# A change to a kernel

A Trainium2 kernel in raw Bass. Each change is traced through the code before it is run; then its result is given, and at the end why.

## The inputs

The reference program's inputs, by name, type and shape:

~~~text
x: float32 [32, 128, 128]
cond_1024: float32 [32, 128]
L0_cond_W: float32 [128, 256]
L0_cond_b: float32 [128]
L0_cond_alpha: float32 [128]
L0_attn_Wq: float32 [128, 128]
L0_attn_bq: float32 [128]
L0_attn_Wk: float32 [128, 128]
L0_attn_bk: float32 [128]
L0_attn_Wv: float32 [128, 128]
L0_attn_bv: float32 [128]
L0_attn_Wo: float32 [128, 128]
L0_attn_bo: float32 [128]
L0_attn_rel_k_emb: float32 [257, 8]
L0_attn_rel_v_emb: float32 [257, 8]
L0_cond2_Wx: float32 [128, 128]
L0_cond2_Wh: float32 [128, 128]
L0_cond2_b: float32 [128]
L0_ffn_router_w: float32 [8, 128]
L0_ffn_expert_w1: float32 [8, 512, 128]
L0_ffn_expert_b1: float32 [8, 512]
L0_ffn_expert_w2: float32 [8, 128, 512]
L0_ffn_expert_b2: float32 [8, 128]
~~~

## The kernel

This version passes the check below. Parts that the changes do not touch are left out, as marked.

~~~python
from contextlib import ExitStack
import concourse.bass as bass
from concourse import mybir
F32 = mybir.dt.float32
BF16 = mybir.dt.bfloat16
F16 = mybir.dt.float16
U32 = mybir.dt.uint32
I32 = mybir.dt.int32
ALU = mybir.AluOpType
ACT = mybir.ActivationFunctionType
AX = mybir.AxisListType
P = 128
B = 32
T = 128
D = 128
H = 16
DH = D // H
QUAD = 4
NHG = H // QUAD
BANK = 512
E = 8
FF = 512
FC = FF // P
TC = BANK // B
NCH = T // TC
JT = BANK // P
GB = 8
# ... lines 28 to 33 left out
MT = NT + 1
REL = 2 * T - 1
NP = 3
KS = NP * NP * DH
def build(nc, a):
    with ExitStack() as ctx:
        def sb(name, shape, dt=F32):
            return ctx.enter_context(nc.sbuf_tensor(name, shape, dt))
        def sem(name):
            return ctx.enter_context(nc.semaphore(name))
        s2_dram = nc.dram_tensor("s2_scratch", (H * B, T, T), F32).ap()
        w2_dram = nc.dram_tensor("w2_scratch", (T * DH, H * B), F32).ap()
        qtb_dram = nc.dram_tensor("qtb_scratch", (NCH, NP, DH * H, BANK), BF16).ap()
# ... lines 47 to 50 left out
        xT = sb("xT", [P, T, B])
        wz, wh = sb("wz", [P, D]), sb("wh", [P, D])
        wq, wk, wv, wo = (sb(n, [P, D]) for n in ("wq", "wk", "wv", "wo"))
        wx2, wh2 = sb("wx2", [P, D]), sb("wh2", [P, D])
        cols = sb("cols", [P, 6])
        bv_bc = sb("bv_bc", [P, D])
        leak = sb("leak", [P, 1])
        hs = sb("hs", [P, T, B])
        OT1 = hs[:].rearrange("p t b -> p (t b)").rearrange("p (b t) -> p b t", t=T)
        att = ctx.enter_context(ExitStack())
        def sba(name, shape, dt=F32):
            return att.enter_context(nc.sbuf_tensor(name, shape, dt))
        VW = NP * (DH + 1)
        V27 = sba("V27", [P, B, H, NP, DH + 1], BF16)
        relv27 = sba("relv27", [P, T, NP, DH + 1], BF16)
# ... lines 66 to 73 stand in the diff
        relkS = sbs("relkS", [KS, REL], BF16)
        relv = sbs("relv", [P, T, DH])
        qf = sbs("qf", [P, B, TC])
        kf = sbs("kf", [P, B, TC])
        qp = [sbs(f"qp{i}", [P, NP, BANK], BF16) for i in range(2)]
        qfull = sbs("qfull", [P, NP, B, T], BF16)
        kfull = sbs("kfull", [P, NP, B, T], BF16)
        QS2 = [sbs(f"QS2_{i}", [KS, H, BANK], BF16) for i in range(2)]
        SETS = TC // 4
# ... lines 83 to 91 stand in the diff
        s_rkw = sem("relative_key_parts_written")
        s_rks = sem("relative_key_stack_loaded")
        s_att_in = sem("attention_weights_loaded")
# ... lines 95 to 103 stand in the diff
        s_kps = sem("key_sums_ready")
        s_qf = sem("queries_copied")
        s_kf = sem("keys_copied")
        s_pc = sem("parts_chain")
        s_qp = sem("query_parts_ready")
        s_kp = sem("key_parts_ready")
        s_qw = [sem(f"query_parts_written{i}") for i in range(2)]
        s_qs = [sem(f"query_stack_loaded{i}") for i in range(2)]
        s_s2 = sem("relative_scores_ready")
        s_s2c = sem("relative_scores_copied")
        s_s2w = [sem(f"relative_scores_written{i}") for i in range(SETS)]
        s_full = sem("full_parts_written")
        s_vps = sem("value_sums_ready")
        s_vf = sem("values_copied")
# ... lines 118 to 155 stand in the diff
                for dst, src in ((wq[:], a["wq"]), (wk[:], a["wk"]), (wv[:], a["wv"]), (wo[:], a["wo"]),
                                 (wx2[:], a["wx2"]), (wh2[:], a["wh2"]),
                                 (ident[:], a["ident"]), (bv_bc[:], a["bv"].partition_broadcast(P))):
                    sp.dma_start(dst, src).then_inc(s_att_in, 16)
                sp.wait_ge(s_rkp, 1)
                for n in range(NP):
# ... lines 162 to 364 stand in the diff
                    link(pool.tensor_copy(parts[1], rest))
                    last(pool.tensor_tensor(parts[2], rest, parts[1], ALU.subtract))
                n_rel = [0]
                def rel_link(op):
                    n_rel[0] += 1
                    op.then_inc(s_rel, 1)
                    pool.wait_ge(s_rel, n_rel[0])
                pool.wait_ge(s_rel_in, 32)
                split([rkp[:, n, :] for n in range(NP)], rk, rel_link, lambda op: op.then_inc(s_rkp, 1))
                for t9 in (V27[:].rearrange("p b h n d -> p (b h) n d"), relv27[:]):
                    pool.memset(t9[:, :, 0, DH:], 1.0)
# ... lines 376 to 407 stand in the diff
                return st4.enter_context(nc.sbuf_tensor(name, shape, dt))
            HH = H // 2
            NU = 2 * GB
            RING = 4
            LEAD = 3
            PAIRS = GB // 2
            PSCALE = 1024.0
            PTh = sb4("PTh", [P, P, T], F16)
            PTl = sb4("PTl", [P, P, T], F16)
            pf = [sb4(f"pf{i}", [P, BANK]) for i in range(2)]
            QS = [sb4(f"QS{i}", [KS, H, 2 * T], BF16) for i in range(2)]
            KSt = [sb4(f"KS{i}", [KS, H, 2 * T], BF16) for i in range(2)]
# ... lines 420 to 422 left out
            wsum = [sb4(f"wsum{i}", [P, H, DH + 1]) for i in range(2)]
# ... lines 424 to 453 left out
            with nc.Block() as block:
                @block.sync
                def _(sp):
# ... lines 457 to 465 left out
                    with sp.Fori(0, 2) as gp:
                        with sp.Fori(0, 2) as gm:
                            g = gp * 2 + gm
                            for u in range(NU):
                                if u % 4 == 0:
                                    sp.wait_ge(s_s1, g * NU + (u - 4 + PRIME))
                                    sp.sem_inc(s_spass, 1)
                                    load_stacks(g, u // 4)
                                sp.wait_ge(s_add, g * NU + u + 1)
                                sp.sem_inc(s_spass, 1)
                                half = u % 2
                                src = s2_in[:, bass.ds(gm * GB + u // 2, 1), half * HH:(half + 1) * HH,
# ... lines 478 to 505 left out
                def _(pe):
# ... lines 507 to 509 left out
                    def content_scores(g, u):
                        bl, half = u // 2, u % 2
                        if u % 4 == 0:
                            p = bl // 2
                            pe.wait_ge(s_qks[p % 2], (g * (PAIRS // 2) + p // 2 + 1) * (32 * NP))
                        pe.wait_ge(s_add, g * NU + u - 1 + RING)
                        x = slice(bl % 2 * T, (bl % 2 + 1) * T)
                        for h in range(HH):
                            mm = pe.matmul(ps[2 * (u % 2) + h // 4][:, h % 4 * T:(h % 4 + 1) * T],
                                           QS[bl // 2 % 2][:, half * HH + h, x],
                                           KSt[bl // 2 % 2][:, half * HH + h, x], start=True, stop=True)
                        mm.then_inc(s_s1, 1)
                    def group(g, last):
                        pe.wait_ge(s_w2n, g * NQC + 1)
                        for s in range(NU + 4):
# ... lines 525 to 528 left out
                            if s < NU:
                                pe.wait_ge(s_exp, g * NU + s + 1)
                                for x in range(2):
# ... lines 532 to 535 left out
                                    for j in range(4):
                                        mm = pe.transpose(ps[4 + x][:, j * T:(j + 1) * T],
                                                          sc[s % RING][:, 4 * x + j, :], ident[:])
                                    mm.then_inc(s_tr, 1)
                            if 3 <= s < NU + 2 and s % 2:
# ... lines 541 to 546 left out
                                for h in range(H):
                                    for part in (PTh, PTl):
                                        mm = pe.matmul(ps[6][:, h * VW:(h + 1) * VW], part[:, bl * H + h, :],
# ... lines 550 to 552 left out
                                mm.then_inc(s_w1, 1)
# ... lines 554 to 559 left out
                        for c in range(NQC + 2):
                            if c < NQC:
# ... lines 562 to 571 left out
                                mm.then_inc(s_w2, 1)
# ... lines 573 to 587 left out
                def _(dve):
# ... lines 589 to 592 left out
                    def normalise(s_chain, links, bank, n, summed, rec, out, ready):
                        parts = ps[bank][:, 0:n * VW].rearrange("p (n x d) -> p n d x", x=NP, d=DH + 1)
                        dve.tensor_reduce(summed[:], parts, AX.X, ALU.add).then_inc(s_chain, 1)
                        dve.wait_ge(s_chain, links + 1)
                        dve.reciprocal(rec[:].unsqueeze(2), summed[:, :, DH:]).then_inc(s_chain, 1)
                        dve.wait_ge(s_chain, links + 2)
                        dve.tensor_tensor(out[:], summed[:, :, 0:DH], rec[:].unsqueeze(2).broadcast_to([P, n, DH]),
                                          ALU.mult).then_inc(ready, 1)
                    def scores(g, u):
                        r = u % RING
                        dve.wait_ge(s_s1, g * NU + u + 1 + PRIME)
                        dve.wait_ge(s_s2l[r], (g * (NU // RING) + u // RING + 1) * 16)
                        dve.wait_ge(s_tr, (g * NU + u + 1) * 2)
                        for x in range(2):
                            op = dve.tensor_tensor(sc[r][:, 4 * x:4 * x + 4, :],
                                                   ps[2 * (u % 2) + x][:].rearrange("p (h k) -> p h k", k=T),
                                                   s2t[r][:, 4 * x:4 * x + 4, :], ALU.add)
                        op.then_inc(s_add, 1)
                        dve.wait_ge(s_add, g * NU + u + 1 + RING)
                        dve.tensor_reduce(mx[r][:], sc[r][:], AX.X, ALU.max).then_inc(s_max, 1)
                    def group(g, last):
                        for s in range(NU + 3):
# ... lines 615 to 624 left out
                            if s < NU:
                                rows = slice(s * HH, s * HH + 4)
                                dve.wait_ge(s_pth, (g * NU + s) * 2 + 1)
                                dve.scalar_tensor_tensor(out=PTl[:, rows, :].rearrange("p h q -> p (h q)"),
                                                         in0=ps[4][:], scalar=PSCALE,
                                                         in1=PTh[:, rows, :].rearrange("p h q -> p (h q)"),
                                                         op0=ALU.mult, op1=ALU.subtract).then_inc(s_ptl, 1)
# ... lines 632 to 644 left out
                def _(act):
# ... lines 646 to 650 left out
                    def numerators(g, u):
                        act.wait_ge(s_sub, g * NU + u + 1)
                        act.activation(sc[u % RING][:], sc[u % RING][:], ACT.Exp, scale=DH ** -0.5).then_inc(s_exp, 1)
# ... lines 654 to 748 left out
        mult = sb("mult", [P, MT])
# ... lines 750 to 816 left out
        with nc.Block() as block:
# ... lines 818 to 846 left out
                def step(i, r, scan_on, route_on):
                    m = i * 2 + r
                    o = 1 - r
                    if not scan_on:
                        pe.wait_ge(s_h2, T + 1)
                    if isinstance(m, int) and m == 1:
                        pe.wait_ge(s_rin, 144)
                        pe.wait_ge(s_init, 1)
                    for j in range(TC):
                        if scan_on:
                            t = m * TC + j
                            pe.matmul(ps[j % 2][:, 0:B], wx2[:], xT[:, bass.ds(t, 1), :], start=True, stop=False)
                            pe.wait_ge(s_h2, t + 1)
                            pe.matmul(ps[j % 2][:, 0:B], wh2[:], before(r, j), start=False, stop=True)\
                              .then_inc(s_r, 1)
                        if not route_on:
                            continue
                        c = m - 1
                        if 2 <= j < 2 + JT:
                            k = j - 2
                            if k == 0:
                                pe.wait_ge(s_slot, c + 1)
                            tile = h2[o][:].rearrange("p t b -> p (t b)")[:, k * P:(k + 1) * P]
                            mm = pe.matmul(ps[2][:, k * E:(k + 1) * E], tile, rwT[:], start=True, stop=True)
                            if k == JT - 1:
                                mm.then_inc(s_lg, 1)
                            mm = pe.transpose(ps[3][:, k * P:(k + 1) * P], tile, ident[:])
                            if k == JT - 1:
                                mm.then_inc(s_rt, 1)
                        if j == 10:
                            pe.wait_ge(s_sel, c + 1)
                            chosen = both[:].rearrange("p j e -> p (j e)")
                            pe.matmul(ps[4][:, 0:JT * E], upper[:], chosen, start=True, stop=True)
                            pe.matmul(ps[4][:, JT * E:2 * JT * E], ones[:], chosen, start=True, stop=True)\
                              .then_inc(s_pos, 1)
# ... lines 882 to 887 left out
                def step(i, r, scan_on, route_on):
                    m = i * 2 + r
                    for j in range(TC):
                        if scan_on:
                            t = m * TC + j
                            act.wait_ge(s_r, t + 1)
                            act.activation(h2[r][:, j, :], ps[j % 2][:, 0:B], ACT.Tanh,
                                           bias=cols[:, 5:6]).then_inc(s_h2, 1)
                        if route_on and j == 9:
                            act.wait_ge(s_ea, m)
                            act.activation(ex[:], lg[:], ACT.Exp).then_inc(s_eb, 1)
# ... lines 899 to 906 left out
                def step(i, r, scan_on, route_on):
                    if not route_on:
                        return
                    m = i * 2 + r
                    c = m - 1
                    o = 1 - r
                    pool.wait_ge(s_slot, c + 2)
                    pool.sem_inc(s_rpass, 1)
                    for k in range(2 * JT):
                        pool.indirect_dma_start(xg_dram, bass.IndirectOffsetOnAxis(slotu[o][:, k:k + 1], 0),
                                                rows[o][:, k, :], None).then_inc(s_sc, 16)
                    pool.wait_ge(s_sc, (c + 1) * (16 * 2 * JT))
                    pool.sem_inc(s_scd, 1)
                steps2(pool, step)
            @block.vector
            def _(dve):
# ... lines 923 to 927 left out
                def step(i, r, scan_on, route_on):
# ... lines 929 to 934 left out
                    def link(op):
                        k[0] += 1
                        op.then_inc(s_v, 1)
                        dve.wait_ge(s_v, c * VLINKS + k[0])
# ... lines 939 to 955 left out
                    dve.tensor_tensor(both[:], sel[:, 0], sel[:, 1], ALU.add).then_inc(s_sel, 1)
# ... lines 957 to 981 left out
                    dve.tensor_reduce(slotf[:], exs[:], AX.X, ALU.add).then_inc(s_slotf, 1)
# ... lines 983 to 1011 left out
        xt = [sb(f"xt{i}", [P, P]) for i in range(2)]
# ... lines 1013 to 1037 left out
        with nc.Block() as block:
            @block.sync
            def _(sp):
                def load(i, k, reused):
# ... lines 1042 to 1045 left out
                    sp.dma_start(xr[k][:], xg_dram[bass.ds(first, P), :]).then_inc(s_xr[k], 16)
# ... lines 1047 to 1052 left out
            def _(pe):
                pe.sem_inc(s_up, 2)
                pe.sem_inc(s_dn, 2)
                def turn(i, k, s):
                    pe.wait_ge(s_xr[k % RX], i * 16 + 16)
                    pe.wait_ge(s_xt, s + 1)
                    pe.transpose(ps[k % 2][:, 0:P], xr[k % RX][:, 0:D], ident[:]).then_inc(s_tx, 1)
                def up(k, s):
# ... lines 1061 to 1063 left out
                    for f in range(FC):
                        mm = pe.matmul(ps[2 + k % 2][:, f * P:(f + 1) * P], w1b[k % 2][:, f * P:(f + 1) * P], xt[k % 2][:],
                                       start=True, stop=True)
                    mm.then_inc(s_up, 1)
# ... lines 1068 to 1070 left out
                def step(i, k, s, has_next, has_second):
                    if has_second:
                        turn(i + (k + 2) // RX, k + 2, s + 2)
                    if has_next:
                        up(k + 1, s + 1)
                    pe.wait_ge(s_hid, s + 3)
                    pe.wait_ge(s_w2r, s + 1)
                    pe.wait_ge(s_yr, s + 1)
                    for f in range(FC):
                        mm = pe.matmul(ps[4 + k % 2][:, 0:D], hid[k % 2][:, f, :], w2b[k % 2][:, f * D:(f + 1) * D],
                                       start=(f == 0), stop=(f == FC - 1))
                    mm.then_inc(s_dn, 1)
                over_tiles(pe, step)
            @block.scalar
            def _(act):
                act.sem_inc(s_hid, 2)
                def gelu(k, s):
                    act.wait_ge(s_up, s + 3)
                    act.wait_ge(s_dn, s + 1)
                    for f in range(FC):
                        op = act.activation(hid[k % 2][:, f, :], ps[2 + k % 2][:, f * P:(f + 1) * P], ACT.Gelu,
                                            bias=w1b[k % 2][:, FF + f:FF + f + 1])
                    op.then_inc(s_hid, 1)
                def weights(k, s):
# ... lines 1095 to 1097 left out
                    act.activation(w1b[k % 2][:].unsqueeze(1), w1a[:, bass.ds(e, 1), :], ACT.Copy).then_inc(s_w1, 1)
# ... lines 1099 to 1102 left out
                def step(i, k, s, has_next, has_second):
                    if has_second:
                        weights(k, s + 2)
                    if has_next:
                        gelu(k + 1, s + 1)
# ... lines 1108 to 1110 left out
                def step(i, k, s, has_next, has_second):
                    pool.wait_ge(s_yr, s + 3)
                    pool.sem_inc(s_tpass, 1)
                    pool.indirect_dma_start(yg_dram, bass.IndirectOffsetOnAxis(xr[k][:, D:].bitcast(U32), 0),
                                            yr[k][:], None).then_inc(s_ys[k], 16)
# ... lines 1116 to 1119 left out
            def _(dve):
                dve.sem_inc(s_xt, 2)
                dve.sem_inc(s_yr, 2)
                def columns(k, s):
                    dve.wait_ge(s_tx, s + 1)
                    dve.wait_ge(s_up, s + 1)
                    dve.tensor_copy(xt[k % 2][:], ps[k % 2][:, 0:P]).then_inc(s_xt, 1)
# ... lines 1127 to 1135 left out
                def step(i, k, s, has_next, has_second):
                    if has_second:
                        columns(k, s + 2)
                    if has_next:
                        weights(k + 1, s + 1)
                    dve.wait_ge(s_dn, s + 3)
                    if not (isinstance(i, int) and i == 0):
                        dve.wait_ge(s_ys[k], i * 16)
                    dve.wait_ge(s_w2r, s + 1)
                    dve.tensor_tensor(yr[k][:], ps[4 + k % 2][:, 0:D], w2b[k % 2][:, FC * D:], ALU.add).then_inc(s_yr, 1)
# ... lines 1146 to 1152 left out
        with nc.Block() as block:
# ... lines 1154 to 1183 left out
            def _(act):
                with act.Fori(0, NCH // 2) as i:
                    for r in range(2):
# ... lines 1187 to 1189 left out
                        act.dma_start(a["out"].rearrange("(c j p) d -> c p j d", j=JT, p=P)[bass.ds(c, 1)]
                                      .rearrange("c p j d -> (c p) j d"), x1r[:, bass.ds(c * JT, JT), :])\
                           .then_inc(s_out[r], 16)
                for r in range(2):
                    act.wait_ge(s_out[r], 16 * (NCH // 2))
def kernel(x, cond_1024, L0_cond_W, L0_cond_b, L0_cond_alpha, L0_attn_Wq, L0_attn_bq, L0_attn_Wk, L0_attn_bk,
           L0_attn_Wv, L0_attn_bv, L0_attn_Wo, L0_attn_bo, L0_attn_rel_k_emb, L0_attn_rel_v_emb,
           L0_cond2_Wx, L0_cond2_Wh, L0_cond2_b, L0_ffn_router_w, L0_ffn_expert_w1, L0_ffn_expert_b1,
           L0_ffn_expert_w2, L0_ffn_expert_b2):
    import numpy as np
    import concourse.bacc as bacc
# ... lines 1201 to 1208 stand in the diff
        "wx2": f(L0_cond2_Wx), "wh2": f(L0_cond2_Wh),
        "cols": np.stack([f(v) for v in (L0_cond_b, L0_cond_alpha, f(L0_attn_bq)[dh], f(L0_attn_bk)[dh], L0_attn_bo,
                                         L0_cond2_b)], axis=1),
        "bv": f(L0_attn_bv),
        "relk": f(L0_attn_rel_k_emb)[REL:0:-1].T,
        "relv": f(L0_attn_rel_v_emb)[REL:0:-1],
        "ident": np.eye(P, dtype=np.float32),
        "w1T": f(L0_ffn_expert_w1).transpose(2, 0, 1),
        "w2T": f(L0_ffn_expert_w2).reshape(E, D, FC, P).transpose(3, 0, 2, 1),
# ... lines 1218 to 1220 left out
        "iota": np.arange(E, dtype=np.float32),
        "upper": np.triu(np.ones((P, P), np.float32), 1),
        "ebase": np.arange(E, dtype=np.float32) * CAP,
        "mult": np.arange(MT, dtype=np.float32) * P,
# ... lines 1225 to 1238 left out
~~~

## The check

Each version is built for the chip and then run in the instruction-level simulator with its race detector on. The run must end, and the outputs must be finite and agree with the reference within bounds. A version can fail by a data race, a semaphore race, a deadlock, NaN or inf, wrong values, a read of memory that it has not written, or a refusal by the build. The simulator fills memory that was never written with NaN and refuses most reads of bytes that still belong to an earlier tile.

## Change 1, to the kernel above

~~~diff
--- before.py
+++ after.py
@@ -66,8 +66,8 @@
         scan = ctx.enter_context(ExitStack())
         def sbs(name, shape, dt=F32):
             return scan.enter_context(nc.sbuf_tensor(name, shape, dt))
-        x0 = sbs("x0", [P, TC, B, 2])
-        h1 = [sbs(f"h1_{i}", [P, TC, B]) for i in range(2)]
+        h0 = sbs("h0", [P, B])
+        xz = [sbs(f"xz{i}", [P, TC, B, 2]) for i in range(2)]
         gl = sbs("gl", [P, B, 2])
         pre = sbs("pre", [P, B, 2])
         rkp = sbs("rkp", [DH, NP, REL], BF16)
@@ -83,9 +83,12 @@
         stage = [sbs(f"s2stage{i}", [P, NHG, 4, T]) for i in range(SETS)]
         rk = stage[0][0:DH].rearrange("p g q k -> p (g q k)")[:, 0:REL]
         vf = [relv[:, i * 4 * H:(i + 1) * 4 * H, :] for i in range(2)] \
-            + [x0[:, 0:TC // 2].rearrange("p t b x -> p (t b x)").rearrange("p (h d) -> p h d", d=DH)]
+            + [xz[0][:, 0:TC // 2].rearrange("p t b x -> p (t b x)").rearrange("p (h d) -> p h d", d=DH)]
         ps = [ctx.enter_context(nc.psum_tensor(f"bank{i}", [P, BANK], F32)) for i in range(8)]
         s_scan_in = sem("scan_inputs_loaded")
+        s_x = sem("inputs_loaded")
+        s_xz = [sem(f"paired_inputs_loaded{i}") for i in range(2)]
+        s_wzx = sem("input_sums_ready")
         s_rel_in = sem("relative_tables_loaded")
         s_rel = sem("relative_table_chain")
         s_rkp = sem("relative_key_parts_ready")
@@ -95,9 +98,6 @@
         s_leak = sem("leak_ready")
         s_gpre = sem("gate_sums_ready")
         s_gate = sem("gate_ready")
-        s_hs = sem("states_kept")
-        s_leaked = sem("leaked_state_ready")
-        s_x0 = sem("paired_inputs_ready")
         s_pre = sem("tanh_input_ready")
         s_h = sem("state_ready")
         s_qps = sem("query_sums_ready")
@@ -118,38 +118,31 @@
         s_v0 = sem("value_first_parts_ready")
         s_vrest = sem("value_first_parts_subtracted")
         s_v1p = sem("value_second_parts_ready")
-        s_pass = sem("gpsimd_wait_passed")
         s_spass = sem("sync_wait_passed")
         s_vp = sem("value_parts_ready")
         s2_out = s2_dram.rearrange("(g n) q k -> n g q k", g=NHG)
         PLINKS = 7
         QLINKS = 4
-        def start1(r, j):
-            return h1[r][:, j - 1, :] if j else h1[1 - r][:, TC - 1, :]
+        def state(t):
+            return hs[:, t, :] if t >= 0 else h0[:]
         def write_full(eng, dram, full):
             eng.dma_start(dram.rearrange("n p x -> p n x"), full[:].rearrange("p n b t -> p n (b t)")).then_inc(s_full, 16)
         VG = B // 4
         REL_LINKS = 9
         def v_part(g, n):
             return V27[:, 4 * g:4 * g + 4].rearrange("p b h n d -> p (b h) n d")[:, :, n, 0:DH]
-        def macros(eng, step):
-            step(0, 0, True, False, False)
-            step(0, 1, True, True, False)
-            with eng.Fori(1, NCH // 2) as i:
-                for r in range(2):
-                    step(i, r, True, True, True)
-            step(NCH // 2, 0, False, True, True)
-            step(NCH // 2, 1, False, False, True)
+        def relk_window(t):
+            return relkS[:, T - 1 - t:2 * T - 1 - t]
         with nc.Block() as block:
             @block.sync
             def _(sp):
-                for r in range(2):
-                    sp.sem_inc(s_qw[r], 16)
-                for s in range(SETS):
-                    sp.sem_inc(s_s2w[s], 16)
-                for dst, src in ((wz[:], a["wz"]), (wh[:], a["wh"]), (h1[1][:, TC - 1, :], a["condT"]),
-                                 (cols[:], a["cols"]), (xT[:], a["xT"])):
+                for dst, src in ((wz[:], a["wz"]), (wh[:], a["wh"]), (h0[:], a["condT"]), (cols[:], a["cols"])):
                     sp.dma_start(dst, src).then_inc(s_scan_in, 16)
+                for m in range(2):
+                    ts = slice(m * TC, (m + 1) * TC)
+                    sp.dma_start(xT[:, ts, :], a["xT"][:, ts, :]).then_inc(s_x, 16)
+                    sp.dma_start(xz[m][:], a["xz"][:, ts]).then_inc(s_xz[m], 16)
+                sp.dma_start(xT[:, 2 * TC:, :], a["xT"][:, 2 * TC:, :]).then_inc(s_x, 16)
                 sp.dma_start(rk, a["relk"]).then_inc(s_rel_in, 16)
                 win = bass.AP(a["relv"].tensor, 0, [[DH, P], [1, T * DH]])
                 sp.dma_start(relv[:].rearrange("p q d -> p (q d)"), win).then_inc(s_rel_in, 16)
@@ -162,203 +155,195 @@
                     sp.dma_start(rk_dram[:, n].rearrange("j d x -> d j x"), rkp[:]).then_inc(s_rkw, 16)
                 sp.wait_ge(s_rkw, 16 * NP)
                 sp.dma_start(relkS[:], rk_dram.rearrange("j i d x -> (j i d) x")).then_inc(s_rks, 16)
-                def write_scores(m, s):
-                    c = m - 2
-                    sp.wait_ge(s_s2c, c * TC + 4 * s + 4 + 4)
-                    sp.sem_inc(s_spass, 1)
-                    sp.dma_start(s2_out[:, :, bass.ds(c * TC + 4 * s, 4), :], stage[s][:]).then_inc(s_s2w[s], 16)
-                def step(i, r, scan_on, proj_on, rel_on):
-                    m = i * 2 + r
-                    before = SETS // 2 if scan_on else 0
-                    if rel_on:
-                        for s in range(before):
-                            write_scores(m, s)
-                    if proj_on:
-                        o = 1 - r
-                        fill = i if r else i - 1
-                        sp.wait_ge(s_qp, m + 1)
-                        sp.sem_inc(s_spass, 1)
-                        sp.dma_start(qtb_dram[bass.ds(m - 1, 1)].rearrange("c i p x -> (c p) i x"), qp[o][:])\
-                          .then_inc(s_qw[o], 16)
-                        sp.wait_ge(s_qw[o], fill * 16 + 32)
-                        sp.sem_inc(s_spass, 1)
-                        if rel_on:
-                            sp.wait_ge(s_s2, (m - 2) * TC + 1)
-                        sp.sem_inc(s_spass, 1)
-                        for n in range(NP):
-                            sp.dma_start(QS2[o][n * NP * DH:(n + 1) * NP * DH], qtb_dram[bass.ds(m - 1, 1)].rearrange(
-                                "c i (d h) x -> (c i d) h x", h=H)).then_inc(s_qs[o], 16)
-                    if proj_on and not scan_on:
+                def load_pairs(m):
+                    sp.wait_ge(s_pre, (m - 1) * TC)
+                    sp.dma_start(xz[m % 2][:], a["xz"][:, m * TC:(m + 1) * TC]).then_inc(s_xz[m % 2], 16)
+                def write_scores(c, s):
+                    sp.wait_ge(s_s2c, c * TC + 4 * s + 4)
+                    sp.dma_start(s2_out[:, :, c * TC + 4 * s:c * TC + 4 * s + 4, :], stage[s][:])\
+                      .then_inc(s_s2w[s], 16)
+                def turn_queries(c):
+                    o = c % 2
+                    sp.wait_ge(s_qp, c + 1)
+                    sp.dma_start(qtb_dram[c].rearrange("i p x -> p i x"), qp[o][:]).then_inc(s_qw[o], 16)
+                    sp.wait_ge(s_qw[o], (c // 2) * 16 + 16)
+                    if c >= 2:
+                        sp.wait_ge(s_s2, (c - 1) * TC)
+                    for n in range(NP):
+                        sp.dma_start(QS2[o][n * NP * DH:(n + 1) * NP * DH],
+                                     qtb_dram[c].rearrange("i (d h) x -> (i d) h x", h=H)).then_inc(s_qs[o], 16)
+                for m in range(NCH + 2):
+                    if 2 <= m < NCH:
+                        load_pairs(m)
+                    for s in range(SETS):
+                        if m >= 2:
+                            write_scores(m - 2, s)
+                        if s == (1 if m < NCH else 0) and 1 <= m <= NCH:
+                            turn_queries(m - 1)
+                    if m == NCH:
                         sp.wait_ge(s_pc, PLINKS * (NCH - 1) + QLINKS)
                         write_full(sp, qbt_dram, qfull)
-                    if rel_on:
-                        for s in range(before, SETS):
-                            write_scores(m, s)
-                macros(sp, step)
                 for s in range(SETS):
-                    sp.wait_ge(s_s2w[s], 16 * NCH + 16)
+                    sp.wait_ge(s_s2w[s], 16 * NCH)
             @block.tensor
             def _(pe):
-                pe.sem_inc(s_s2, 1)
-                pe.wait_ge(s_scan_in, 16 * 5)
-                def project(w, bank, r, lo, n):
-                    return pe.matmul(ps[bank][:, lo * B:(lo + n) * B], w[:], h1[1 - r][:, lo:lo + n, :],
+                pe.wait_ge(s_scan_in, 16 * 4)
+                def project(w, bank, m, lo, n):
+                    return pe.matmul(ps[bank][:, lo * B:(lo + n) * B], w[:], hs[:, m * TC + lo:m * TC + lo + n, :],
                                      start=True, stop=True)
-                def step(i, r, scan_on, proj_on, rel_on):
-                    m = i * 2 + r
-                    if proj_on and not rel_on:
-                        pe.wait_ge(s_att_in, 16 * 8)
-                        pe.wait_ge(s_rks, 16)
-                    if proj_on and not scan_on:
-                        pe.wait_ge(s_h, T + 1)
-                        pe.wait_ge(s_qf, m)
-                        project(wq, 2, r, 0, TC).then_inc(s_qps, 1)
-                        pe.wait_ge(s_kf, m)
-                        project(wk, 3, r, 0, TC).then_inc(s_kps, 1)
-                        pe.wait_ge(s_hs, NCH)
-                        for g in range(VG):
-                            if g >= 2:
-                                pe.wait_ge(s_vf, g - 1)
-                            for j in range(4):
-                                mm = pe.matmul(ps[g % 2][:, j * D:(j + 1) * D], hs[:, :, 4 * g + j], wv[:],
-                                               start=True, stop=True)
-                            mm.then_inc(s_vps, 1)
+                def input_sums(m, lo, n):
+                    if lo == 0:
+                        pe.wait_ge(s_x, 16 * min(m + 1, 3))
+                    pe.matmul(ps[m % 2][:, lo * B:(lo + n) * B], wz[:], xT[:, m * TC + lo:m * TC + lo + n, :],
+                              start=True, stop=False, skip_group_check=True)
+                def scores(c, j):
+                    t = c * TC + j
+                    if j == 0:
+                        pe.wait_ge(s_qs[c % 2], (c // 2 + 1) * (16 * NP))
+                    if t >= 4:
+                        pe.wait_ge(s_s2c, t - 3)
+                    for g in range(NHG):
+                        mm = pe.matmul(ps[4 + j % 4][:, g * T:(g + 1) * T], QS2[c % 2][:, 4 * g:4 * g + 4, j::TC],
+                                       relk_window(t), start=True, stop=True)
+                    mm.then_inc(s_s2, 1)
+                input_sums(0, 0, TC)
+                for m in range(NCH):
                     for j in range(TC):
-                        if scan_on:
-                            t = m * TC + j
-                            pe.matmul(ps[j % 2][:, 0:B], wz[:], xT[:, bass.ds(t, 1), :], start=True, stop=False)
-                            pe.wait_ge(s_h, t + 1)
-                            pe.matmul(ps[j % 2][:, 0:B], wh[:], start1(r, j), start=False, stop=True)\
-                              .then_inc(s_gpre, 1)
-                            if proj_on and j < 8:
-                                if j == 0:
-                                    pe.wait_ge(s_qf, m)
-                                if j == 4:
-                                    pe.wait_ge(s_kf, m)
-                                mm = project(wk if j >= 4 else wq, 2 + j // 4, r, 4 * (j % 4), 4)
-                                if j % 4 == 3:
-                                    mm.then_inc(s_kps if j >= 4 else s_qps, 1)
-                        if rel_on:
-                            c = m - 2
-                            if j == 0:
-                                pe.wait_ge(s_qs[r], i * (16 * NP))
-                            pe.wait_ge(s_s2c, c * TC + j + 1)
-                            for g in range(NHG):
-                                mm = pe.matmul(ps[4 + j % 4][:, g * T:(g + 1) * T],
-                                               QS2[r][:, 4 * g:4 * g + 4, j::TC],
-                                               relk_window(c, j), start=True, stop=True)
-                            mm.then_inc(s_s2, 1)
-                def relk_window(c, j):
-                    return relkS[:, bass.ds(c * (-TC) + (T - 1 - j), T)]
-                macros(pe, step)
+                        t = m * TC + j
+                        if t:
+                            pe.wait_ge(s_h, t)
+                        pe.matmul(ps[m % 2][:, j * B:(j + 1) * B], wh[:], state(t - 1), start=False, stop=True,
+                                  skip_group_check=True).then_inc(s_gpre, 1)
+                        if m >= 2:
+                            scores(m - 2, j)
+                        if m >= 1 and j < 8:
+                            if m == 1 and j == 0:
+                                pe.wait_ge(s_att_in, 16 * 8)
+                                pe.wait_ge(s_rks, 16)
+                            if m >= 2 and j == 0:
+                                pe.wait_ge(s_qf, 4 * (m - 1))
+                            if m >= 2 and j == 4:
+                                pe.wait_ge(s_kf, 4 * (m - 1))
+                            mm = project(wk if j >= 4 else wq, 2 + j // 4, m - 1, 4 * (j % 4), 4)
+                            if j % 4 == 3:
+                                mm.then_inc(s_kps if j >= 4 else s_qps, 1)
+                        if 8 <= j < 12 and m + 1 < NCH:
+                            input_sums(m + 1, 4 * (j - 8), 4)
+                pe.wait_ge(s_h, T)
+                pe.wait_ge(s_qf, 4 * (NCH - 1))
+                project(wq, 2, NCH - 1, 0, TC).then_inc(s_qps, 1)
+                pe.wait_ge(s_kf, 4 * (NCH - 1))
+                project(wk, 3, NCH - 1, 0, TC).then_inc(s_kps, 1)
+                for g in range(VG):
+                    if g >= 2:
+                        pe.wait_ge(s_vf, g - 1)
+                    for j in range(4):
+                        mm = pe.matmul(ps[g % 2][:, j * D:(j + 1) * D], hs[:, :, 4 * g + j], wv[:],
+                                       start=True, stop=True)
+                    mm.then_inc(s_vps, 1)
+                for c in (NCH - 2, NCH - 1):
+                    for j in range(TC):
+                        scores(c, j)
             @block.scalar
             def _(act):
-                act.sem_inc(s_h, 1)
-                act.sem_inc(s_qf, 1)
-                act.sem_inc(s_kf, 1)
                 act.preload_act_table_set("sigmoid_and_others")
-                act.wait_ge(s_scan_in, 16 * 5)
-                def step(i, r, scan_on, proj_on, rel_on):
-                    m = i * 2 + r
+                act.wait_ge(s_scan_in, 16 * 4)
+                act.wait_ge(s_leak, 1)
+                act.activation(gl[:, :, 1], h0[:], ACT.Copy, scale=leak[:, 0:1])
+                def copy_part(full, bank, bias, lo, n, done):
+                    act.activation(full[:, :, lo:lo + n].rearrange("p b t -> p t b"),
+                                   ps[bank][:, lo * B:(lo + n) * B].rearrange("p (t b) -> p t b", b=B), ACT.Identity,
+                                   bias=cols[:, bias:bias + 1]).then_inc(done, 1)
+                for m in range(NCH):
                     for j in range(TC):
-                        if scan_on:
-                            t = m * TC + j
-                            act.wait_ge(s_gpre, t + 1)
-                            act.activation(gl[:, :, 0], ps[j % 2][:, 0:B], ACT.Sigmoid, bias=cols[:, 0:1]).then_inc(s_gate, 1)
-                            act.wait_ge(s_pre, t + 1)
-                            act.activation(h1[r][:, j, :], pre[:, :, 1], ACT.Tanh)\
-                               .then_inc(s_h, 1)
-                        if proj_on and j == 4:
-                            act.wait_ge(s_qps, m)
-                            act.wait_ge(s_qp, m)
-                            act.activation(qf[:].rearrange("p b t -> p t b"), ps[2][:].rearrange("p (t b) -> p t b", b=B), ACT.Identity,
-                                           bias=cols[:, 2:3]).then_inc(s_qf, 1)
-                        if proj_on and j == 8:
-                            act.wait_ge(s_kps, m)
-                            act.wait_ge(s_kp, m)
-                            act.activation(kf[:].rearrange("p b t -> p t b"),
-                                           ps[3][:].rearrange("p (t b) -> p t b", b=B), ACT.Identity,
-                                           bias=cols[:, 3:4]).then_inc(s_kf, 1)
-                    if proj_on and not scan_on:
-                        act.wait_ge(s_rel, REL_LINKS)
-                        for s in range(VG + 1):
-                            if s < VG:
-                                act.wait_ge(s_vf, s + 1)
-                                act.activation(v_part(s, 0), vf[s % 3], ACT.Copy).then_inc(s_v0, 1)
-                            if s >= 1:
-                                act.wait_ge(s_vrest, s)
-                                act.activation(v_part(s - 1, 1), vf[(s - 1) % 3], ACT.Copy).then_inc(s_v1p, 1)
-                macros(act, step)
-                act.wait_ge(s_kp, NCH + 1)
+                        t = m * TC + j
+                        act.wait_ge(s_gpre, t + 1)
+                        act.activation(gl[:, :, 0], ps[m % 2][:, j * B:(j + 1) * B], ACT.Sigmoid, bias=cols[:, 0:1])\
+                           .then_inc(s_gate, 1)
+                        act.wait_ge(s_pre, t + 1)
+                        act.activation(hs[:, t, :], pre[:, :, 1], ACT.Tanh).then_inc(s_h, 1)
+                        if t + 1 < T:
+                            act.wait_ge(s_h, t + 1)
+                            act.activation(gl[:, :, 1], hs[:, t, :], ACT.Copy, scale=leak[:, 0:1])
+                        if m >= 1 and 4 <= j < 8:
+                            if j == 4:
+                                act.wait_ge(s_qps, m)
+                                if m >= 2:
+                                    act.wait_ge(s_qp, m - 1)
+                            copy_part(qf, 2, 2, 4 * (j - 4), 4, s_qf)
+                        if m >= 1 and 8 <= j < 12:
+                            if j == 8:
+                                act.wait_ge(s_kps, m)
+                                if m >= 2:
+                                    act.wait_ge(s_kp, m - 1)
+                            copy_part(kf, 3, 3, 4 * (j - 8), 4, s_kf)
+                act.wait_ge(s_qps, NCH)
+                act.wait_ge(s_qp, NCH - 1)
+                copy_part(qf, 2, 2, 0, TC, s_qf)
+                act.wait_ge(s_kps, NCH)
+                act.wait_ge(s_kp, NCH - 1)
+                copy_part(kf, 3, 3, 0, TC, s_kf)
+                act.wait_ge(s_rel, REL_LINKS)
+                for s in range(VG + 1):
+                    if s < VG:
+                        act.wait_ge(s_vf, s + 1)
+                        act.activation(v_part(s, 0), vf[s % 3], ACT.Copy).then_inc(s_v0, 1)
+                    if s >= 1:
+                        act.wait_ge(s_vrest, s)
+                        act.activation(v_part(s - 1, 1), vf[(s - 1) % 3], ACT.Copy).then_inc(s_v1p, 1)
+                act.wait_ge(s_kp, NCH)
                 act.wait_ge(s_pc, PLINKS * NCH)
                 write_full(act, kbt_dram, kfull)
                 act.wait_ge(s_full, 32)
             @block.vector
             def _(dve):
-                dve.sem_inc(s_s2c, 4)
-                dve.wait_ge(s_scan_in, 16 * 5)
+                dve.wait_ge(s_scan_in, 16 * 4)
                 dve.tensor_scalar(leak[:], cols[:, 1:2], -1.0, 1.0, ALU.mult, ALU.add).then_inc(s_leak, 1)
-                dve.wait_ge(s_leak, 1)
-                dve.memset(x0[:, :, :, 0], 0.0)
-                def keep(m, r):
-                    dve.tensor_scalar(hs[:, bass.ds((m - 1) * TC, TC), :], h1[1 - r][:], 1.0, None, ALU.mult)\
-                        .then_inc(s_hs, 1)
-                def step(i, r, scan_on, proj_on, rel_on):
-                    m = i * 2 + r
-                    if isinstance(m, int) and m == 1:
-                        dve.wait_ge(s_rkp, 1)
-                    if proj_on and not scan_on:
-                        dve.wait_ge(s_h, T + 1)
-                        keep(m, r)
-                        dve.wait_ge(s_rel, REL_LINKS)
-                        for s in range(VG + 2):
-                            if s < VG:
-                                dve.wait_ge(s_vps, s + 1)
-                                dve.tensor_tensor(vf[s % 3].rearrange("p (b h) d -> p b (h d)", b=4),
-                                                  ps[s % 2][:].rearrange("p (b e) -> p b e", b=4),
-                                                  bv_bc[:].unsqueeze(1).broadcast_to([P, 4, D]), ALU.add)\
-                                    .then_inc(s_vf, 1)
-                            if 1 <= s <= VG:
-                                g = s - 1
-                                dve.wait_ge(s_v0, g + 1)
-                                dve.tensor_tensor(vf[g % 3], vf[g % 3], v_part(g, 0), ALU.subtract)\
-                                    .then_inc(s_vrest, 1)
-                            if s >= 2:
-                                g = s - 2
-                                dve.wait_ge(s_v1p, g + 1)
-                                dve.tensor_tensor(v_part(g, 2), vf[g % 3], v_part(g, 1), ALU.subtract)\
-                                    .then_inc(s_vp, 1)
-                                dve.wait_ge(s_vp, g + 1)
+                def copy_scores(c, j):
+                    dve.wait_ge(s_s2, c * TC + j + 1)
+                    if c and j % 4 == 0:
+                        dve.wait_ge(s_s2w[j // 4], c * 16)
+                    dve.tensor_copy(stage[j // 4][:, :, j % 4, :],
+                                    ps[4 + j % 4][:].rearrange("p (g k) -> p g k", k=T)).then_inc(s_s2c, 1)
+                for m in range(NCH):
                     for j in range(TC):
-                        if scan_on:
-                            t = m * TC + j
-                            dve.wait_ge(s_h, t + 1)
-                            if j == 0:
-                                dve.tensor_scalar(x0[:, :, :, 1], xT[:, bass.ds(t, TC), :], 1.0, None, ALU.mult)\
-                                    .then_inc(s_x0, 1)
-                                dve.wait_ge(s_x0, m + 1)
-                            dve.tensor_scalar(gl[:, :, 1], start1(r, j), leak[:, 0:1], None,
-                                              ALU.mult).then_inc(s_leaked, 1)
-                            dve.wait_ge(s_leaked, t + 1)
-                            dve.wait_ge(s_gate, t + 1)
-                            dve.tensor_tensor_scan(pre[:].rearrange("p b x -> p (b x)"),
-                                                   x0[:, j].rearrange("p b x -> p (b x)"),
-                                                   gl[:].rearrange("p b x -> p (b x)"), 0.0, ALU.mult, ALU.add)\
-                                .then_inc(s_pre, 1)
-                        if proj_on and scan_on and j == 0:
-                            keep(m, r)
-                        if rel_on:
-                            c = m - 2
-                            dve.wait_ge(s_s2, c * TC + j + 2)
-                            if j % 4 == 0:
-                                dve.wait_ge(s_s2w[j // 4], c * 16 + 16)
-                            dve.tensor_copy(stage[j // 4][:, :, j % 4, :],
-                                            ps[4 + j % 4][:].rearrange("p (g k) -> p g k", k=T)).then_inc(s_s2c, 1)
-                macros(dve, step)
+                        t = m * TC + j
+                        if j == 0:
+                            dve.wait_ge(s_xz[m % 2], (m // 2 + 1) * 16)
+                        if m == 1 and j == 0:
+                            dve.wait_ge(s_rkp, 1)
+                        dve.wait_ge(s_gate, t + 1)
+                        dve.tensor_tensor_scan(pre[:].rearrange("p b x -> p (b x)"),
+                                               xz[m % 2][:, j].rearrange("p b x -> p (b x)"),
+                                               gl[:].rearrange("p b x -> p (b x)"), 0.0, ALU.mult, ALU.add)\
+                            .then_inc(s_pre, 1)
+                        if m >= 2:
+                            copy_scores(m - 2, j)
+                dve.wait_ge(s_pre, T)
+                dve.wait_ge(s_rel, REL_LINKS)
+                for s in range(VG + 2):
+                    if s < VG:
+                        dve.wait_ge(s_vps, s + 1)
+                        dve.tensor_tensor(vf[s % 3].rearrange("p (b h) d -> p b (h d)", b=4),
+                                          ps[s % 2][:].rearrange("p (b e) -> p b e", b=4),
+                                          bv_bc[:].unsqueeze(1).broadcast_to([P, 4, D]), ALU.add)\
+                            .then_inc(s_vf, 1)
+                    if 1 <= s <= VG:
+                        g = s - 1
+                        dve.wait_ge(s_v0, g + 1)
+                        dve.tensor_tensor(vf[g % 3], vf[g % 3], v_part(g, 0), ALU.subtract)\
+                            .then_inc(s_vrest, 1)
+                    if s >= 2:
+                        g = s - 2
+                        dve.wait_ge(s_v1p, g + 1)
+                        dve.tensor_tensor(v_part(g, 2), vf[g % 3], v_part(g, 1), ALU.subtract)\
+                            .then_inc(s_vp, 1)
+                        dve.wait_ge(s_vp, g + 1)
+                for c in (NCH - 2, NCH - 1):
+                    for j in range(TC):
+                        copy_scores(c, j)
             @block.gpsimd
             def _(pool):
-                pool.sem_inc(s_qp, 1)
-                pool.sem_inc(s_kp, 1)
                 def split(parts, rest, link, last):
                     link(pool.tensor_copy(parts[0], rest))
                     link(pool.tensor_tensor(rest, rest, parts[0], ALU.subtract))
@@ -376,32 +361,25 @@
                     rel_link(pool.memset(t9[:, :, 1:, DH:], 0.0))
                 split([relv27[:, :, n, 0:DH] for n in range(NP)], relv[:], rel_link, rel_link)
                 assert n_rel[0] == REL_LINKS
-                def step(i, r, scan_on, proj_on, rel_on):
-                    if not proj_on:
-                        return
-                    m = i * 2 + r
-                    o = 1 - r
-                    fill = i if r else i - 1
-                    ts = bass.ds((m - 1) * TC, TC)
-                    n = [0]
-                    def link(op):
-                        n[0] += 1
-                        op.then_inc(s_pc, 1)
-                        pool.wait_ge(s_pc, (m - 1) * PLINKS + n[0])
-                        pool.sem_inc(s_pass, 1)
-                    pool.wait_ge(s_qf, m + 1)
-                    pool.wait_ge(s_qw[o], fill * 16 + 16)
-                    pool.sem_inc(s_pass, 1)
+                n = [0]
+                def link(op):
+                    n[0] += 1
+                    op.then_inc(s_pc, 1)
+                    pool.wait_ge(s_pc, n[0])
+                for c in range(NCH):
+                    o = c % 2
+                    ts = slice(c * TC, (c + 1) * TC)
+                    copies = 4 * (c + 1) if c < NCH - 1 else 4 * (NCH - 1) + 1
+                    pool.wait_ge(s_qf, copies)
+                    if c >= 2:
+                        pool.wait_ge(s_qw[o], (c // 2) * 16)
                     split([qp[o][:, x, :] for x in range(NP)], qf[:].rearrange("p b t -> p (b t)"), link,
                           lambda op: op.then_inc(s_qp, 1))
-                    pool.wait_ge(s_qp, m + 1)
-                    pool.sem_inc(s_pass, 1)
+                    pool.wait_ge(s_qp, c + 1)
                     link(pool.tensor_copy(qfull[:, :, :, ts], qp[o][:].rearrange("p i (b t) -> p i b t", t=TC)))
-                    pool.wait_ge(s_kf, m + 1)
-                    pool.sem_inc(s_pass, 1)
+                    pool.wait_ge(s_kf, copies)
                     split([kfull[:, x, :, ts] for x in range(NP)], kf[:], link, lambda op: op.then_inc(s_kp, 1))
-                    assert n[0] == PLINKS
-                macros(pool, step)
+                    assert n[0] == PLINKS * (c + 1)
         scan.close()
         with ExitStack() as st4:
             def sb4(name, shape, dt=F32):
@@ -1201,8 +1179,10 @@
     from concourse.bass_utils import run_bass_kernel_spmd
     f = np.asarray
     dh = np.arange(P).reshape(H, DH).T.ravel()
+    xt = f(x).transpose(2, 1, 0)
     arrays = {
-        "xT": f(x).transpose(2, 1, 0),
+        "xT": xt,
+        "xz": np.stack([np.zeros_like(xt), xt], axis=-1),
         "condT": f(cond_1024).T,
         "wh": f(L0_cond_W)[:, :D].T, "wz": f(L0_cond_W)[:, D:].T,
         "wq": f(L0_attn_Wq)[dh].T, "wk": f(L0_attn_Wk)[dh].T, "wv": f(L0_attn_Wv).T, "wo": f(L0_attn_Wo).T,
~~~

### Trace

1. Hunks in order.
- Buffers: `x0` and `h1` go; `h0` [P, B] and `xz[0..1]` [P, TC, B, 2] come. `vf[2]` aliases `xz[0]`.
- Semaphores: `s_x`, `s_xz[2]`, `s_wzx` are added; `s_hs`, `s_leaked`, `s_x0`, `s_pass` go; the initial `sem_inc` credits go.
- SP: `xT` arrives in three DMAs on `s_x`, `xz` in double-buffered DMAs; score writes and query turns are unrolled.
- PE: `input_sums` writes wz products for a whole macro into `ps[m % 2]`; the wh matmul adds to them per step.
- ACT: the leak copy moves here; tanh writes `hs`; qf and kf are copied in quarters.
- DVE: the scan reads `xz`; copies of scores follow it.
- Pool: unrolled, with `copies` counts.
- Host: `xz` interleaves zero and x.

2. Space. Before, `x0` took 16·32·2·4 = 4096 bytes and two `h1` 2·2048. After, two `xz` take 8192 and `h0` 128. Growth is 128 bytes; the remaining declarations are partly left out, so no total is formed.

3. Loading of `xT`. SP issues, with no wait between them:
`sp.dma_start(xT[:, ts, :], a["xT"][:, ts, :]).then_inc(s_x, 16)` for m = 0 and 1, then `sp.dma_start(xT[:, 2 * TC:, :], ...).then_inc(s_x, 16)`.
PE waits at `lo == 0`: `pe.wait_ge(s_x, 16 * min(m + 1, 3))`, so 16 for m=0, 32 for m=1, 48 from m=2.
Does 16 mean that slice 0 has landed? Three DMAs with 16 increments each can be in flight. The Trainium skill, on DMA, states that the increments come from up to 16 engines finishing independently, and that two DMAs in flight on one semaphore can fill each other's count. Nine engines finished with DMA 0 and seven with DMA 1 already give 16, with parts of slice 0 still on the way. The issuing queue does not order completions.
Another wait that might cover it: `pe.wait_ge(s_scan_in, 16 * 4)` counts wz, wh, h0 and cols only. Nothing else precedes `input_sums(0, 0, TC)`, PE's first instruction. Only the value 48 would be unambiguous. The wait of 16, and likewise 32, can be met by different increments. This is a semaphore race, and the read of `xT` behind it is unordered with the load.

4. The other shared DMA semaphores. `s_scan_in` is awaited at its full 64, `s_rel_in` at 32, `s_rkw` at 16·NP, `s_att_in` at 128. `s_xz[m % 2]` has one DMA in flight: `load_pairs(m)` waits `s_pre >= (m-1)*TC`, and DVE's scans of m-2 came after `s_xz` reached `(m // 2) * 16`. `s_qs[o]` has NP DMAs awaited as a full 48 each; the next set follows `s_s2 >= (c-1)*TC`, behind PE's own wait. `s_x` stands alone in being read part-way.

5. Accumulation in `ps[m % 2]`. m=0: one `start=True` matmul covers 512 columns, setting all bits, and wh with `start=False` adds. For m+1=1, at j=8..11 of m=0, four calls `input_sums(m + 1, 4 * (j - 8), 4)` each have `start=True` on bank 1, columns 0:128, 128:256, 256:384, 384:512.
Does the second call disturb the first? The Trainium skill's PSUM page says that `first_mm` clears the written bits of the whole 2 KiB bank over its quadrants, leaving the data. After the fourth call only columns 384:512 have bits set. At t=16, wh on columns 0:32 with `start=False` meets clear bits and overwrites: the wz term is lost. The same holds for j=0..11 of every macro from 1 on; only j=12..15 add properly. The gates, then hs, then everything after, would be finite and wrong. `skip_group_check=True` silences a check without changing the bits.

6. Bank conflicts in the scan. PE writes column j of `ps[m % 2]` after `s_h >= t`; tanh t-1 follows the gate read of t-1 on ACT, so that read has ended. `input_sums(m+1)` goes into the other bank, whose last gate read belongs to m-1, behind `s_h`. Closed by `pe.wait_ge(s_h, t)`.

7. The leak copy. `act.activation(gl[:, :, 1], hs[:, t, :], ACT.Copy, scale=leak[:, 0:1])` carries no increment. The scan of t+1 waits `s_gate >= t+2`, from the sigmoid behind the copy; the ACT queue is strict FIFO, so that increment comes after it. Its own read of `hs` follows `act.wait_ge(s_h, t + 1)`; its overwrite of `gl` follows `act.wait_ge(s_pre, t + 1)`. The first copy has `s_leak` and `s_scan_in`.

8. Counts for qf and kf. Chunks 0 to 6 give 4 each, 28; the last gives 1, 29. Pool's `copies` is 4, 8, ..., 28, 29. ACT overwrites qf after `s_qp >= m-1`, and kf after `s_kp`. PE reuses bank 2 after `s_qf >= 4*(m-1)`. These agree.

9. Deadlock. At m=2 SP's `write_scores(0, 0)` needs `s_s2c >= 4`, reached at j=3; `turn_queries(1)` needs `s_qp >= 2`, from quarters copied at j=4..7. `load_pairs(3)` needs `s_pre >= 32`, finished with macro 1. At m=8, PE's tail scores for chunk 6 need the stack turned at m=7, and chunk 7's is turned after `write_scores(6, 0)`. DVE's score copies follow the values phase, whose `s_v0` and `s_v1p` come from ACT's tail, so the order has no cycle.

10. Aliases. `vf[2]` on `xz[0]` is written after `dve.wait_ge(s_pre, T)`, so its last scan is over. `stage[0]`, holding `rk`, is first overwritten in macro 2, after `dve.wait_ge(s_rkp, 1)` at m=1. Both are covered.

11. Weighing. Two faults stand. The part-way wait on `s_x` is met at PE's first matmul and can be judged from the increments alone, whatever the timing. The lost wz terms are certain on every schedule where written bits clear by bank, but they show only in the final comparison. With the race detector on, the ambiguous wait should be reported first; were it tolerated, wrong values would follow. The forecast is a semaphore race.

Verdict before the run: it fails with a semaphore race (chance of passing: 8 in 100).

### Result

The version failed with a semaphore race.

~~~text
SemaphoreRace: PE (I-217) waits for semaphore $101 inputs_loaded >= 16, which can be met by SP (I-56) (incremented it to 16) and also by SP (I-60) (incremented it to 48): on hardware the wait may pass after either.
~~~

## Trying a fix

Step 3 found it: `inputs_loaded` ($101) is `s_x`, I-217 PE's 16-wait, I-56 and I-60 (48) the first and third `xT` loads. A semaphore per load is needed; the 32-wait shares the slip. Step 5's fault is mended too: one full-bank `input_sums`, as for m=0.

~~~diff
--- before.py
+++ after.py
@@ -87,5 +87,5 @@
         ps = [ctx.enter_context(nc.psum_tensor(f"bank{i}", [P, BANK], F32)) for i in range(8)]
         s_scan_in = sem("scan_inputs_loaded")
-        s_x = sem("inputs_loaded")
+        s_x = [sem(f"inputs_loaded{i}") for i in range(3)]
         s_xz = [sem(f"paired_inputs_loaded{i}") for i in range(2)]
         s_wzx = sem("input_sums_ready")
@@ -141,7 +141,7 @@
                 for m in range(2):
                     ts = slice(m * TC, (m + 1) * TC)
-                    sp.dma_start(xT[:, ts, :], a["xT"][:, ts, :]).then_inc(s_x, 16)
+                    sp.dma_start(xT[:, ts, :], a["xT"][:, ts, :]).then_inc(s_x[m], 16)
                     sp.dma_start(xz[m][:], a["xz"][:, ts]).then_inc(s_xz[m], 16)
-                sp.dma_start(xT[:, 2 * TC:, :], a["xT"][:, 2 * TC:, :]).then_inc(s_x, 16)
+                sp.dma_start(xT[:, 2 * TC:, :], a["xT"][:, 2 * TC:, :]).then_inc(s_x[2], 16)
                 sp.dma_start(rk, a["relk"]).then_inc(s_rel_in, 16)
                 win = bass.AP(a["relv"].tensor, 0, [[DH, P], [1, T * DH]])
@@ -194,5 +194,5 @@
                 def input_sums(m, lo, n):
                     if lo == 0:
-                        pe.wait_ge(s_x, 16 * min(m + 1, 3))
+                        pe.wait_ge(s_x[min(m, 2)], 16)
                     pe.matmul(ps[m % 2][:, lo * B:(lo + n) * B], wz[:], xT[:, m * TC + lo:m * TC + lo + n, :],
                               start=True, stop=False, skip_group_check=True)
@@ -228,6 +228,6 @@
                             if j % 4 == 3:
                                 mm.then_inc(s_kps if j >= 4 else s_qps, 1)
-                        if 8 <= j < 12 and m + 1 < NCH:
-                            input_sums(m + 1, 4 * (j - 8), 4)
+                        if j == 8 and m + 1 < NCH:
+                            input_sums(m + 1, 0, TC)
                 pe.wait_ge(s_h, T)
                 pe.wait_ge(s_qf, 4 * (NCH - 1))
~~~

Each of the three semaphores receives one load's 16 increments, so a wait of 16 means that slice has landed. One `start=True` matmul now sets the bits of all 512 columns, so every `wh` product is added to its `wz` product. The bank's earlier gate reads already lie behind `s_h`. Two more semaphores are taken, against a total partly left out. A fault in unprinted lines or a further hidden race could remain, but a pass is likely. Chance of passing: 85 in 100.

The patched version passed the check.

The pass confirms that a semaphore per load clears the reported race; the patched version was not run on a chip. The waits on `s_x[0]` and `s_x[1]` now each count one load, with no wait added between the loads. A semaphore per load was not the only cure: on one semaphore, a wait for the full 48 would count all three loads. The single `input_sums(m + 1, 0, TC)` gives up the spread over j=8..11. No run tested that hunk alone, so the wrong values of step 5 remain unproven by a run.

## Why change 1 failed

The Trainium skill's DMA page gives the rule: a DMA's 16 increments come from engines that finish independently, so two DMAs in flight on one semaphore can fill each other's count. Before the change, `xT` was one of five loads on `s_scan_in`, and PE waited for the full `16 * 5`. The fault could show on a chip too: the matmul could read `xT` before slice 0 has landed, and that page reports such stale reads on trn2.

The trace in hindsight. Step 3 decided it, and the result bears it out for the wait of 16; the wait of 32 is not named in the message.

Step 5 named a second fault, the four `start=True` pieces of one bank. The patched version does not have it: one matmul over the whole bank sets the bits of all its columns before any `wh` product arrives. The wrong values that it predicted were never seen in a run, since the race stopped the check first and the patch changed both places at once. Step 2 left its space total open because of left-out lines.

To carry over. When several DMAs share a semaphore, check every wait on it for less than their total: unless the later DMAs are ordered after that wait, or after the increments that it counts, the value does not show which DMA has landed. When a PSUM bank is filled in pieces that lie in the same quadrants, and an earlier piece is still to be accumulated onto when a later one starts, check that no piece after the first has `start=True`, or fill the bank with one matmul.
